# A change to a kernel

A Trainium2 kernel in raw Bass. Each change is traced through the code before it is run; then its result is given, and at the end why.

## The inputs

From the reference program:

~~~python
kernel_name = 'mk_flamingo_gated_d2_seqx_r8_46c3a9'
~~~

The reference program's inputs, by name, type and shape:

~~~text
x: float32 [16, 128, 256]
ctx_2048: float32 [16, 128, 256]
mask_Bx1x2048_fk1: float32 [16, 1, 256]
g_xattn: float32 [2]
g_ffn: float32 [2]
L0_xattn_Wq: float32 [128, 128]
L0_xattn_bq: float32 [128]
L0_xattn_Wk: float32 [128, 128]
L0_xattn_bk: float32 [128]
L0_xattn_Wv: float32 [128, 128]
L0_xattn_bv: float32 [128]
L0_ffn_gate_w: float32 [1024, 256]
L0_ffn_gate_b: float32 [1024]
L0_ffn_val_w: float32 [1024, 256]
L0_ffn_val_b: float32 [1024]
L0_ffn_out_w: float32 [256, 1024]
L0_ffn_out_b: float32 [256]
L1_xattn_q_w: float32 [256, 2048]
L1_xattn_q_b: float32 [2048]
L1_xattn_k_w: float32 [256, 2048]
L1_xattn_k_b: float32 [2048]
L1_xattn_v_w: float32 [256, 2048]
L1_xattn_v_b: float32 [2048]
L1_xattn_ki_w: float32 [256, 2048]
L1_xattn_ki_b: float32 [2048]
L1_xattn_vi_w: float32 [256, 2048]
L1_xattn_vi_b: float32 [2048]
L1_xattn_o_w: float32 [2048, 256]
L1_xattn_o_b: float32 [256]
L1_xattn_nq_s: float32 [2048]
L1_xattn_nkt_s: float32 [2048]
L1_xattn_nki_s: float32 [2048]
L1_ffn_positions: int32 [2, 128]
L1_ffn_ln1_w: float32 [256]
L1_ffn_ln2_w: float32 [256]
L1_ffn_q_w: float32 [3072, 256]
L1_ffn_kv_w: float32 [4160, 256]
L1_ffn_o_w: float32 [256, 2048]
L1_ffn_gate_w: float32 [16, 256]
L1_ffn_w1: float32 [16, 352, 256]
L1_ffn_w2: float32 [16, 256, 176]
L1_ffn_sh_gu_w: float32 [704, 256]
L1_ffn_sh_down_w: float32 [256, 352]
~~~

## The kernel

This version passes the check below. Parts that the changes do not touch are left out, as marked.

~~~python
import numpy as np
from contextlib import ExitStack
import concourse.bass as bass
from concourse import mybir
from concourse.bass import ds
F32 = mybir.dt.float32
F32R = mybir.dt.float32r
BF16 = mybir.dt.bfloat16
ALU = mybir.AluOpType
ACT = mybir.ActivationFunctionType
AX = mybir.AxisListType
P = 128
BATCHES, TOKENS, DIM = 16, 128, 256
# ... lines 14 to 20 left out
ROUND = 12582912.0
class Scope:
# ... lines 23 to 29 left out
    def sb(self, name, shape, dt=F32):
        return self.stack.enter_context(self.nc.sbuf_tensor(f"{self.tag}_{name}", shape, dt))
    def ps(self, name, shape, dt=F32):
        return self.stack.enter_context(self.nc.psum_tensor(f"{self.tag}_{name}", shape, dt))
    def sem(self, name):
        self.sems.append(self.nc.alloc_semaphore(f"{self.tag}_{name}"))
        return self.sems[-1]
def after(eng, sem, value):
    if not (isinstance(value, int) and value <= 0):
        eng.wait_ge(sem, value)
# ... lines 40 to 50 left out
def make_resident(nc, stack, io):
    x = stack.enter_context(nc.sbuf_tensor("x_sb", [P, BATCHES, DIM], F32))
    ident = stack.enter_context(nc.sbuf_tensor("ident", [P, P], F32))
# ... lines 54 to 64 left out
def attend_channels(nc, res, io, gate):
    x_sb, ident = res["x"], res["ident"]
    with ExitStack() as stack:
# ... lines 68 to 89 left out
        xn = s.sb("xn", [P, 2, DIM])
# ... lines 91 to 110 left out
        add = s.sb("add", [P, DIM])
# ... lines 112 to 136 left out
        rden_ready, x_done = s.sem("rden_ready"), s.sem("x_done")
        heads = nc.dram_tensor("a_heads", (2, 2, P, DIM), F32, kind="Internal").ap()
        U = A_HEADS
        ALL = BATCHES * U
        FIRST = 4
        SLOTS = range(-U, ALL + 4 * U)
# ... lines 143 to 189 left out
        with nc.Block() as block:
            @block.sync
            def _(sp):
                lo, rest = slice(0, FIRST), slice(FIRST, BATCHES)
                sp.dma_start(x_sb[:, lo, :], io["x"][lo].rearrange("b p n -> p b n")).then_inc(ld_x[0], 16)
# ... lines 195 to 198 left out
                sp.dma_start(x_sb[:, rest, :], io["x"][rest].rearrange("b p n -> p b n")).then_inc(ld_x[1], 16)
                sp.dma_start(g[:, :], gate.broadcast_to([P, 1])).then_inc(ld_g, 16)
# ... lines 201 to 234 left out
            def _(pool):
# ... lines 236 to 241 left out
                def centre(b):
# ... lines 243 to 246 left out
                    pool.tensor_tensor(xm[:, b % 2, :], xn[:, b % 2, :], tm[:, b, :], ALU.mult).then_inc(xm_ready, 1)
# ... lines 248 to 262 left out
                def close(b):
# ... lines 264 to 266 left out
                    pool.tensor_tensor(add[:, :], num[:, b % 2, :], rden[:, :], ALU.mult).then_inc(x_done, 1)
                    pool.wait_ge(x_done, 3 * b + 1)
                    pool.tensor_tensor(add[:, :], add[:, :], tgm[:, b % 2, :], ALU.mult).then_inc(x_done, 1)
                    pool.wait_ge(x_done, 3 * b + 2)
                    pool.tensor_tensor(x_sb[:, b, :], x_sb[:, b, :], add[:, :], ALU.add).then_inc(x_done, 1)
# ... lines 272 to 289 left out
            def _(act):
                lo, rest = slice(0, FIRST), slice(FIRST, BATCHES)
                act.dma_start(tm[:, lo, :].rearrange("p b n -> p (b n)"),
                              io["mask"][:, 0:FIRST * DIM].broadcast_to([P, FIRST * DIM])).then_inc(ld_m[0], 16)
# ... lines 294 to 302 left out
                act.activation(wh[:, :], wraw[:, :], ACT.Copy).then_inc(w_hi, 1)
                act.wait_ge(ld_b, 32)
                act.activation(bhi[:, :], braw[:, :], ACT.Copy).then_inc(b_hi, 1)
                act.wait_ge(ld_e, 16)
                act.activation(mhi[:, :], mraw[:, :], ACT.Copy).then_inc(m_hi, 1)
                def normal_x(b):
                    act.wait_ge(nbias_ready, 2 if b >= FIRST else 1)
                    after(act, xm_ready, b - 1)
                    act.activation(xn[:, b % 2, :], x_sb[:, b, :], ACT.Identity, scale=rstd[:, b:b + 1],
                                   bias=nbias[:, b:b + 1]).then_inc(xn_ready, 1)
# ... lines 313 to 317 left out
                def round_piece(b, kind, part):
# ... lines 319 to 324 left out
                    act.activation(hi[:, part, :, :], proj[bank_of(b, kind, part)][:, :, :], ACT.Copy).then_inc(hi_s, 1)
                def read_v(b):
# ... lines 327 to 329 left out
                    act.activation(vT[:, b % A_BUFS, :, :, 0:A_HD],
                                   proj[bank_of(b, "v", 0)][:, :, 0:P].rearrange("p t (h d) -> p t h d", h=A_HEADS),
                                   ACT.Copy).then_inc(v_ready, 1)
                def read_maxima(b):
# ... lines 334 to 337 left out
                    act.activation(mT[:, b % 2, :], s1[use % S1_BANKS][0:A_HEADS, 0, :], ACT.Copy, scale=-1.0)\
                        .then_inc(mT_ready, 1)
                def gated_mask(b):
                    act.wait_ge(ld_m[b >= FIRST], 16)
                    after(act, x_done, 3 * (b - 2) + 2)
                    act.activation(tgm[:, b % 2, :], tm[:, b, :], ACT.Copy, scale=tg[:, 0:1]).then_inc(tgm_ready, 1)
                def exponential(w):
# ... lines 345 to 349 left out
                    act.activation(prob[:, w % PR, :, :], s2[w % 2][:, :, :], ACT.Exp, scale=1.0 / A_ROOT)\
                        .then_inc(prob_ready, 1)
                def copy_out(b, half):
# ... lines 353 to 355 left out
                    act.activation(osb[:, b % 2, 2 * half:2 * half + 2, :], out[:, :, :], ACT.Copy)\
                        .then_inc(out_copied, 1)
                for t in SLOTS:
# ... lines 359 to 374 left out
            def _(pe):
# ... lines 376 to 454 left out
                for t in SLOTS:
# ... lines 456 to 473 left out
            def _(dve):
                def statistics(a, b, base):
                    for n in range(a, b):
                        dve.bn_stats(stats[:, n, :], x_sb[:, n, :]).then_inc(ln_own, 1)
# ... lines 478 to 490 left out
                dve.tensor_tensor(wl[:, :], wraw[:, :], wh[:, :].bitcast(F32), ALU.subtract).then_inc(w_lo, 1)
# ... lines 492 to 512 left out
                def take_max(b, u):
# ... lines 514 to 517 left out
                    dve.tensor_reduce(mx[:, b % 2, :, h], s1[s1_use(b, u) % S1_BANKS][:, :, :], AX.X, ALU.max)\
                        .then_inc(max_ready, 1)
                def invert(b, k):
                    c = slice(P * k, P * k + P)
                    dve.wait_ge(moved[b % 2], 32 * (b // 2 + 1))
                    after(dve, x_done, 3 * (b - 1) + 1)
                    dve.reciprocal(rden[:, c], den[:, b % 2, c]).then_inc(rden_ready, 1)
                for t in SLOTS:
# ... lines 526 to 534 left out
                dve.wait_ge(x_done, 3 * BATCHES)
def bit_linear_ffn(nc, res, gate_w, val_w, out_w, bias, bias_part, out_b, gate, blank_rows):
    x_sb, ident = res["x"], res["ident"]
    HID = 4 * DIM
# ... lines 539 to 544 stand in the diff
        tmp = s.sb("tmp", [P, 3, KT * HID])
        junk = s.sb("junk", [P, KT * HID])
        back = s.sb("back", [P, 1])
        wq = s.sb("wq", [P, 3, KT * HID], BF16)
        braw = s.sb("braw", [3, 2, HID])
        bpart = s.sb("bpart", [3, 1])
        bcoef = s.sb("bcoef", [3, 2])
        bneg = s.sb("bneg", [3, 2, HID], F32R)
        brow = s.sb("brow", [P, 2, HID], F32R)
# ... lines 554 to 564 left out
        gwt = s.sb("gwt", [P, 1])
# ... lines 566 to 570 left out
        xn = s.sb("xn", [P, BATCHES, DIM])
        gx = s.sb("gx", [P, BATCHES])
        rx = s.sb("rx", [P, BATCHES])
        sx = s.sb("sx", [P, BATCHES])
        sc = s.sb("sc", [P, 2, BATCHES])
        sparts = [s.sb(f"sparts{k}", [P, 2, n]) for k, n in enumerate((FIRST, BATCHES - FIRST))]
        sT = [s.sb(f"sT{k}", [2 * n, P]) for k, n in enumerate((FIRST, BATCHES - FIRST))]
        sraw = s.sb("sraw", [3, BATCHES * P])
        srow = s.sb("srow", [P, BATCHES * P], F32R)
        xr = s.sb("xr", [P, 2, DIM])
# ... lines 581 to 601 stand in the diff
        wabs_ready, w_psum, w_own, rgw_ready = (s.sem(n) for n in ("wabs_r", "w_psum", "w_own", "rgw_r"))
        rounded, clipped, weights_ready = (s.sem(n) for n in ("rounded", "clipped", "weights_r"))
        coef_ready = s.sem("coef_r")
        bneg_ready, brow_ready, sc_ready, gwt_ready = (s.sem(n) for n in ("bneg_r", "brow_r", "sc_r", "gwt_r"))
        xr_ready, xq_ready, xT_psum, xT_ready = (s.sem(n) for n in ("xr_r", "xq_r", "xT_psum", "xT_r"))
        g_psum, v_psum, silu_ready, h_ready = (s.sem(n) for n in ("g_psum", "v_psum", "silu_r", "h_r"))
# ... lines 608 to 614 stand in the diff
        def part_of(n):
            return 1 if n < FIRST else 2
        with nc.Block() as block:
            @block.sync
            def _(sp):
                for k, w in enumerate((gate_w, val_w, out_w)):
                    sp.dma_start(raw[:, k, :], w).then_inc(ld_w[k], 16)
                sp.dma_start(braw[:, :, :].rearrange("p w n -> p (w n)"), bias).then_inc(ld_b, 16)
                sp.dma_start(bpart[:, :], bias_part).then_inc(ld_b, 16)
                sp.dma_start(g[:, :], gate.broadcast_to([P, 1])).then_inc(ld_b, 16)
                sp.dma_start(obb[:, :], out_b.broadcast_to([P, DIM])).then_inc(ld_b, 16)
                for k, (a, b) in enumerate(PARTS):
                    sp.wait_ge(sT_ready, k + 1)
# ... lines 628 to 633 stand in the diff
                pool.memset(ones[:, :], 1.0).then_inc(consts_ready, 1)
                pool.memset(back[:, :], ROUND).then_inc(consts_ready, 1)
                pool.tensor_copy(identb[:, :], ident[:, :]).then_inc(consts_ready, 1)
                pool.wait_ge(consts_ready, 4)
                for k, (a, b) in enumerate(PARTS):
                    pool.wait_ge(var_ready, k + 1)
                    pool.tensor_tensor(rstd[:, a:b], var[:, a:b], half[:, a:b], ALU.pow).then_inc(rstd_ready, 1)
                    if k == 0:
# ... lines 642 to 650 stand in the diff
                    act.wait_ge(ld_w[k], 16)
                    after(act, wabs_ready, k)
                    act.activation(junk[:, :], raw[:, k, :], ACT.Abs, accum_out=wabs[:, k:k + 1]).then_inc(wabs_ready, 1)
                def split_scale(k):
                    a, b = PARTS[k]
                    act.wait_ge(sx_ready, k + 1)
                    act.activation(sparts[k][:, 0, :].bitcast(F32R), sx[:, a:b], ACT.Copy).then_inc(s_hi, 1)
                def scale_rows(k):
                    a, b = PARTS[k]
                    act.wait_ge(ld_s, 48 * (k + 1))
                    act.wait_ge(rows_blank, 2)
                    act.activation(srow[0:3, P * a:P * b], sraw[:, P * a:P * b], ACT.Copy).then_inc(srow_ready, 1)
# ... lines 663 to 669 stand in the diff
                    act.activation(tmp[:, k, :], raw[:, k, :], ACT.Identity, scale=rgw[:, k:k + 1], bias=back[:, 0:1])\
                        .then_inc(rounded, 1)
                def negated_bias(k):
                    act.wait_ge(coef_ready, k + 1)
                    act.activation(bneg[:, k, :], braw[:, k, :], ACT.Copy, scale=bcoef[:, k:k + 1]).then_inc(bneg_ready, 1)
                def rounded_x(n):
                    act.wait_ge(sx_ready, part_of(n))
                    act.wait_ge(consts_ready, 4)
                    after(act, xq_ready, n - 1)
                    act.activation(xr[:, n % 2, :], xn[:, n, :], ACT.Identity, scale=sx[:, n:n + 1], bias=back[:, 0:1])\
                        .then_inc(xr_ready, 1)
                def turned_x(n):
                    act.wait_ge(xT_psum, n + 1)
                    after(act, v_psum, 2 * (n - 2))
                    act.activation(xqT[:, n % 3, :, :], xT_ps[:, :, :], ACT.Copy).then_inc(xT_ready, 1)
                def silu(n, c):
                    if c == 0:
                        act.wait_ge(sc_ready, part_of(n))
                    act.wait_ge(g_psum, 2 * n + c + 1)
                    after(act, h_ready, 2 * (n - 1) + c + 1)
                    act.activation(gs[:, HALF * c:HALF * c + HALF], gv[c][:, :], ACT.Silu, scale=sc[:, 0, n:n + 1])\
                        .then_inc(silu_ready, 1)
                def rounded_h(n, c):
# ... lines 693 to 699 stand in the diff
                    after(act, o_psum, n)
                    act.activation(hqT[:, :, :], hT_ps[:, :, :], ACT.Copy).then_inc(hT_ready, 1)
                absolute(0)
                split_scale(0)
                rounded_x(0)
                absolute(1)
                turned_scale(0)
# ... lines 707 to 719 stand in the diff
                scaled_weights(1)
                negated_bias(1)
                scale_rows(0)
                absolute(2)
                act.wait_ge(tanh_ready, 1)
                act.activation(obt[:, :], obb[:, :], ACT.Copy, scale=tg[:, 0:1]).then_inc(obt_ready, 1)
                rounded_x(2)
                turned_x(1)
                act.activation(warm[:, :], back[:, :], ACT.Silu).then_inc(warm_done, 1)
                split_scale(1)
                for n in SLOTS:
                    if known(n + 1):
                        silu(n + 1, 0)
                        silu(n + 1, 1)
                    if n == -1:
# ... lines 735 to 749 stand in the diff
                    pe.wait_ge(consts_ready, 4)
                    pe.wait_ge(wabs_ready, k + 1)
                    after(pe, w_own, 2 * k)
                    pe.matmul(w_ps[:, k:k + 1], ones[:, :], wabs[:, k:k + 1], start=True, stop=True).then_inc(w_psum, 1)
                def turn_scale(k):
                    a, b = PARTS[k]
# ... lines 756 to 762 stand in the diff
                    after(pe, xT_ready, n)
                    for k in range(KT):
                        mm = pe.transpose(xT_ps[:, k, :], xq[:, n % 2, P * k:P * k + P], identb[:, :])
                    mm.then_inc(xT_psum, 1)
                def branch(n, w):
# ... lines 768 to 770 left out
                    for c in range(2):
                        o = gv[2 * w + c]
                        after(pe, (silu_ready, h_ready)[w], 2 * (n - 1) + c + 1)
                        for k in range(KT):
                            col = HID * k + HALF * c
                            pe.matmul(o[:, :], xqT[:, n % 3, k, :], wq[:, w, col:col + HALF],
                                      start=(k == 0), stop=False)
                        if c == 0:
                            pe.wait_ge(srow_ready, part_of(n))
# ... lines 780 to 787 left out
                        mm = pe.transpose(hT_ps[:, k, :], hq[:, P * k:P * k + P], identb[:, :])
                    mm.then_inc(hT_psum, 1)
                def project(n):
                    pe.wait_ge(hT_ready, n + 1)
# ... lines 792 to 800 stand in the diff
                turn_scale(0)
                weight_sum(1)
                for n in SLOTS:
                    if known(n + 1):
# ... lines 805 to 807 left out
                    if known(n + 2):
                        branch(n + 2, 0)
                    if known(n - 1):
                        project(n - 1)
                    if known(n + 3):
# ... lines 813 to 815 left out
                    if known(n):
                        turn_h(n)
            @block.vector
            def _(dve):
                def statistics(a, b):
                    base = 2 * a
                    for n in range(a, b):
                        dve.bn_stats(stats[:, n, :], x_sb[:, n, :]).then_inc(ln_own, 1)
# ... lines 824 to 828 left out
                def normalise(k):
                    a, b = PARTS[k]
                    dve.wait_ge(rstd_ready, k + 1)
                    for n in range(a, b):
                        dve.tensor_scalar(xn[:, n, :], x_sb[:, n, :], mv[:, n, 0:1], rstd[:, n:n + 1],
                                          ALU.subtract, ALU.mult).then_inc(xn_ready, 1)
                    dve.wait_ge(xn_ready, b)
                    dve.tensor_reduce(gx[:, a:b], xn[:, a:b, :], AX.X, ALU.max, apply_absolute_value=True)\
# ... lines 837 to 842 left out
                    dve.tensor_scalar(sx[:, a:b], rx[:, a:b], 127.0, None, ALU.mult).then_inc(sx_ready, 1)
                def scale_rest(k):
                    a, b = PARTS[k]
                    dve.wait_ge(s_hi, k + 1)
                    dve.wait_ge(sx_ready, k + 1)
                    dve.tensor_tensor(sparts[k][:, 1, :], sx[:, a:b], sparts[k][:, 0, :], ALU.subtract).then_inc(s_lo, 1)
                def weight_scale(k):
                    dve.wait_ge(w_psum, k + 1)
                    dve.tensor_scalar(gw[:, k:k + 1], w_ps[:, k:k + 1], 1.0 / (DIM * HID), 1e-5, ALU.mult, ALU.max)\
# ... lines 852 to 855 left out
                def clip_weights(k):
                    dve.wait_ge(rounded, k + 1)
                    dve.tensor_scalar(tmp[:, k, :], tmp[:, k, :], ROUND - 1.0, ROUND + 1.0, ALU.max, ALU.min)\
                        .then_inc(clipped, 1)
                    dve.wait_ge(clipped, k + 1)
                    dve.tensor_scalar(wq[:, k, :], tmp[:, k, :], ROUND, None, ALU.subtract).then_inc(weights_ready, 1)
# ... lines 862 to 865 left out
                def bias_rows(k):
                    dve.wait_ge(bneg_ready, k + 1)
                    dve.wait_ge(rows_blank, 2)
                    dve.scalar_tensor_tensor(brow[0:3, k, :], braw[:, k, :], rgw[0:3, k:k + 1], bneg[:, k, :].bitcast(F32),
                                             ALU.mult, ALU.add).then_inc(brow_ready, 1)
                def token_scales(k):
                    a, b = PARTS[k]
                    dve.wait_ge(w_own, 4)
                    dve.wait_ge(sx_ready, k + 1)
                    dve.tensor_scalar(sc[:, 0, a:b], gx[:, a:b], gw127[:, 0:1], None, ALU.mult)
                    dve.tensor_scalar(sc[:, 1, a:b], gx[:, a:b], gw127[:, 1:2], None, ALU.mult).then_inc(sc_ready, 1)
                def quantise_x(n):
                    dve.wait_ge(xr_ready, n + 1)
                    after(dve, xT_psum, n - 1)
                    dve.tensor_scalar(xq[:, n % 2, :], xr[:, n % 2, :], ROUND, 127.0, ALU.subtract, ALU.min)\
                       .then_inc(xq_ready, 1)
                def hidden(n, c):
# ... lines 883 to 902 stand in the diff
                    after(dve, hT_psum, n)
                    dve.tensor_scalar(hq[:, cols], hr[:, cols], ROUND, 127.0, ALU.subtract, ALU.min).then_inc(hq_ready, 1)
                def add_out(n):
# ... lines 906 to 912 stand in the diff
                normalise(0)
                scale_rest(0)
                weight_scale(0)
                bias_coefficient(0)
# ... lines 917 to 929 left out
                dve.wait_ge(w_own, 6)
                dve.wait_ge(tanh_ready, 1)
                dve.tensor_tensor(gwt[:, :], gw[:, 2:3], tg[:, :], ALU.mult).then_inc(gwt_ready, 1)
                dve.wait_ge(gwt_ready, 1)
# ... lines 934 to 949 stand in the diff
HEADS, HD = 16, 128
INNER = HEADS * HD
GB = 4
# ... lines 953 to 956 left out
def prepare_tokens(nc, x_sb, ident, xn, xTh, xTl, eps, weight=None, centre=False, fetch=None, saved=None):
    with ExitStack() as stack:
# ... lines 959 to 965 left out
        turned = [s.ps(f"turned{k}", [P, KT, 2, P]) for k in range(4)]
# ... lines 967 to 970 left out
        with nc.Block() as block:
            @block.sync
            def _(sp):
                if weight is not None:
                    sp.dma_start(wb[:, :], weight.broadcast_to([P, DIM])).then_inc(ld, 16)
# ... lines 976 to 986 left out
            def _(pe):
                for m in range(PAIRS):
                    pe.wait_ge(xn_ready, 2 * m + 2)
                    after(pe, lo_ready, m - 3)
                    for b in range(2):
                        for k in range(KT):
                            mm = pe.transpose(turned[m % 4][:, k, b, :], xn[:, 2 * m + b, P * k:P * k + P], ident[:, :])
                    mm.then_inc(turned_psum, 1)
            @block.scalar
            def _(act):
                for m in range(PAIRS):
                    act.wait_ge(turned_psum, m + 1)
                    act.activation(xTh[:, :, 2 * P * m:2 * P * m + 2 * P],
                                   turned[m % 4][:, :, :, :].rearrange("p k b t -> p k (b t)"), ACT.Copy)\
                        .then_inc(hi_ready, 1)
            @block.vector
            def _(dve):
                def statistics(n):
                    for b in range(BATCHES):
                        dve.bn_stats(stats[:, b, :], x_sb[:, b, :]).then_inc(own, 1)
# ... lines 1007 to 1011 left out
                if centre:
# ... lines 1013 to 1016 left out
                    for b in range(BATCHES):
                        dve.tensor_scalar(x_sb[:, b, :], x_sb[:, b, :], mv[:, b, 0:1], rstd[:, b:b + 1],
                                          ALU.subtract, ALU.mult).then_inc(own, 1)
# ... lines 1020 to 1031 left out
                def normalise(b):
                    if weight is None:
                        dve.tensor_scalar(xn[:, b, :], x_sb[:, b, :], mv[:, b, 0:1], rstd[:, b:b + 1],
                                          ALU.subtract, ALU.mult).then_inc(xn_ready, 1)
                    else:
                        dve.scalar_tensor_tensor(xn[:, b, :], x_sb[:, b, :], rstd[:, b:b + 1], wb[:, :],
# ... lines 1038 to 1040 left out
                for m in range(PAIRS):
# ... lines 1042 to 1045 left out
                    cols = slice(2 * P * m, 2 * P * m + 2 * P)
                    dve.tensor_tensor(xTl[:, :, cols], turned[m % 4][:, :, :, :].rearrange("p k b t -> p k (b t)"),
                                      xTh[:, :, cols].bitcast(F32), ALU.subtract).then_inc(lo_ready, 1)
def row_norms(nc, ident, xn, xTh, xTl, cTh, cTl, rqs, nrqs, rkb, wT, ctx_sb, raw, loads, x_sb, ob, g):
    with ExitStack() as stack:
        s = Scope(nc, stack, "r")
        GW = DIM + 2
        ORDER = (1, 0)
        gh = s.sb("gh", [P, 2, KT, GW], F32R)
# ... lines 1055 to 1066 left out
        g_ps = [s.ps(f"g{k}", [P, GW]) for k in range(2)]
        bb_ps = s.ps("bb_ps", [P, 2])
        y_ps = [s.ps(f"y{k}", [P, GW]) for k in range(2)]
        b_ps = [s.ps(f"b{k}", [P, P]) for k in range(2)]
        ld_w, ld_c, ld_ct, ld_b = loads
        tg = s.sb("tg", [P, 1])
        tanh_ready, ob_ready, x_done = s.sem("tanh_ready"), s.sem("ob_ready"), s.sem("x_done")
# ... lines 1074 to 1079 left out
        with nc.Block() as block:
# ... lines 1081 to 1089 left out
            def _(act):
# ... lines 1091 to 1093 left out
                act.activation(cTh[:, :, :], raw[:, :, :], ACT.Copy).then_inc(c_hi, 1)
                for n, w in enumerate(ORDER):
                    for k in range(KT):
                        act.wait_ge(g_psum, KT * n + k + 1)
                        act.activation(gh[:, w, k, :], g_ps[k][:, :], ACT.Copy).then_inc(g_hi, 1)
                for b in range(BATCHES):
                    act.wait_ge(b_psum, b + 1)
                    act.activation(rkb[:, b, :], b_ps[b % 2][:, :], ACT.Copy).then_inc(rkb_ready, 1)
            @block.tensor
            def _(pe):
# ... lines 1104 to 1115 left out
                for m, w in enumerate(ORDER):
# ... lines 1117 to 1120 left out
                    for b in range(BATCHES):
                        y = y_ps[n % 2]
                        cols = slice(P * b, P * b + P)
                        after(pe, y_read, 2 * (n - 1))
                        for k in range(KT):
                            pe.matmul(y[:, :], th[:, k, cols], gh[:, w, k, :], start=(k == 0), stop=False)
                            pe.matmul(y[:, :], th[:, k, cols], gl[:, w, k, :], start=False, stop=False)
                            mm = pe.matmul(y[:, :], tl[:, k, cols], gh[:, w, k, :], start=False, stop=(k == KT - 1))
# ... lines 1129 to 1135 left out
            def _(dve):
# ... lines 1137 to 1139 left out
                dve.tensor_reduce(bsum[:, :], bsq[:, :, :], AX.X, ALU.add).then_inc(bsum_ready, 1)
# ... lines 1141 to 1143 left out
                for b in range(BATCHES):
                    dve.tensor_tensor(x_sb[:, b, :], x_sb[:, b, :], ob[:, :], ALU.add).then_inc(x_done, 1)
                dve.wait_ge(c_hi, 1)
                dve.tensor_tensor(cTl[:, :, :], raw[:, :, :], cTh[:, :, :].bitcast(F32), ALU.subtract).then_inc(c_lo, 1)
                for m, w in enumerate(ORDER):
                    for k in range(KT):
                        dve.wait_ge(g_hi, KT * m + k + 1)
                        dve.tensor_tensor(gl[:, w, k, :], g_ps[k][:, :], gh[:, w, k, :].bitcast(F32), ALU.subtract)\
# ... lines 1152 to 1183 left out
                dve.wait_ge(x_done, BATCHES)
# ... lines 1185 to 1205 left out
def attend_tokens(nc, tag, x_sb, ident, q_parts, kv_parts, first, cols, gate, rowmul, rqs, nrqs):
    normed = cols is not None
    QC = 4 * HD
    with ExitStack() as stack:
# ... lines 1210 to 1256 left out
        def known(t):
            return not isinstance(t, int) or 0 <= t < UNITS * QUADS
# ... lines 1259 to 1265 left out
        with nc.Block() as block:
            @block.sync
            def _(sp):
                if normed:
                    sp.dma_start(allb[:, :, :], cols).then_inc(ld_b, 16)
                    sp.dma_start(g[:, :], gate.broadcast_to([P, 1])).then_inc(ld_b, 16)
# ... lines 1272 to 1293 left out
            def _(act):
# ... lines 1295 to 1297 left out
                def split_qk(i, h):
# ... lines 1299 to 1304 left out
                    act.activation(wqkv_h[:, 0:2, :, c], raw_qk[:, :, :, c], ACT.Copy).then_inc(wqk_hi, 1)
# ... lines 1306 to 1310 left out
                def split_o(i, h):
# ... lines 1312 to 1316 left out
                    act.activation(wo_h[:, h, :], raw_vo[:, DIM * h:DIM * h + DIM], ACT.Copy).then_inc(wo_hi, 1)
# ... lines 1318 to 1326 left out
                def exponentials(t, k):
                    g_, p = k // 4, k % 2
                    act.wait_ge(nb_ready, t + 1)
                    for b in range(GB):
                        r = GB * g_ + b
                        ins = act.activation(prob[:, p, b, :], prob[:, p, b, :], ACT.Exp, bias=nb[:, p, b:b + 1],
                                             scale=rqs[:, r:r + 1], accum_out=sums[:, p, b:b + 1])
                    ins.then_inc(exp_ready, 1)
                def copy_pT(t, k):
                    act.wait_ge(pT_psum, t + 1)
                    after(act, oT_psum, t - 1)
                    act.activation(pT[:, k % 2, :, :], pT_ps[:, :, :], ACT.Copy).then_inc(pT_ready, 1)
                def round_oT(t, k):
                    act.wait_ge(oT_psum, t + 1)
                    after(act, acc_psum, t - 1)
                    if normed:
                        ins = act.activation(oT_h[:, k % 2, :, :], oT_ps[:, :, :], ACT.Identity,
                                             bias=bv[:, k % 4:k % 4 + 1])
# ... lines 1345 to 1374 left out
            def _(pool):
                def split_v(i):
                    pool.wait_ge(wv_hi, i + 1)
                    pool.tensor_tensor(wqkv_l[:, 2, :, :], raw_vo[:, :].rearrange("p (k c) -> p k c", k=KT),
                                       wqkv_h[:, 2, :, :].bitcast(F32), ALU.subtract).then_inc(wv_lo, 1)
# ... lines 1380 to 1489 left out
            def _(dve):
# ... lines 1491 to 1542 left out
                def shift(t, k):
# ... lines 1544 to 1550 left out
                    dve.tensor_reduce(mx[:, p, :], prob[:, p, :, :], AX.X, ALU.max).then_inc(mx_ready, 1)
# ... lines 1552 to 1565 left out
                def add_group(i, k):
# ... lines 1567 to 1569 left out
                    dve.tensor_tensor(x_sb[:, b, :], x_sb[:, b, :], acc[:, :, :], ALU.add).then_inc(x_added, 1)
# ... lines 1571 to 1608 left out
def text_free_attention(nc, res, ctx_in, ctxT, wqT, wkT, w, cols, key_norm, out_b, gate):
    x_sb, ident = res["x"], res["ident"]
    with ExitStack() as stack:
# ... lines 1612 to 1620 left out
        with ExitStack() as inner:
            i = Scope(nc, inner, "ci")
            xn = i.sb("xn", [P, BATCHES, DIM])
# ... lines 1624 to 1629 left out
            def fetch(sp):
# ... lines 1631 to 1634 left out
                sp.dma_start(ob[:, :], out_b.broadcast_to([P, DIM])).then_inc(ld_b, 16)
                sp.dma_start(g[:, :], gate.broadcast_to([P, 1])).then_inc(ld_b, 16)
# ... lines 1637 to 1642 left out
QHD = 192
PAIRS_ALL = BATCHES * TOKENS * TOPK
SLOT_TILES = PAIRS_ALL // P + EXPERTS - 1
META = 2 * EXPERTS
ROW = DIM + META
# ... lines 1648 to 1654 left out
TABLE = 80
PLANE = BATCHES * TOKENS
PLANES = 2
Y_BUFS = 4
class ExpertWeights:
# ... lines 1660 to 1676 left out
    def split_lo(self, dve, big, e):
        c = 2 * W_COLS * e
        dve.wait_ge(self.w_hi, e + 1)
        dve.tensor_tensor(big[:, c + W_COLS:c + 2 * W_COLS], self.raw[:, e % RAW_BUFS, :],
                          big[:, c:c + W_COLS].bitcast(F32), ALU.subtract).then_inc(self.w_lo, 1)
def sort_and_share(nc, x_sb, ident, first, big, ln2, gate_w, gu_w, down_w, consts, gate, slots, filled):
# ... lines 1683 to 1696 left out
    with ExitStack() as stack:
# ... lines 1698 to 1757 left out
        with nc.Block() as block:
            @block.sync
            def _(sp):
                sp.dma_start(wb[:, :], ln2.broadcast_to([P, DIM])).then_inc(ld_n, 16)
# ... lines 1762 to 1764 left out
                sp.dma_start(g[:, :], gate.broadcast_to([P, 1])).then_inc(ld_t, 16)
# ... lines 1766 to 1774 left out
            def _(pool):
# ... lines 1776 to 1787 left out
                pool.wait_ge(filled, 32)
# ... lines 1789 to 1875 left out
            def _(act):
# ... lines 1877 to 1881 left out
                def round_hid(t):
# ... lines 1883 to 1885 left out
                    act.activation(hid_h[r, t % 2, :], hid[r, t % 2, :], ACT.Copy).then_inc(hid_hi, 1)
                act.wait_ge(ld_g, 16)
                act.activation(gw[:, :, 0, :], raw_g[:, :, :], ACT.Copy).then_inc(gw_hi, 1)
                for m in range(PAIRS):
                    act.wait_ge(turned_psum, m + 1)
                    act.activation(xTh[:, :, 2 * P * m:2 * P * m + 2 * P],
                                   turned[m % 4][:, :, :, :].rearrange("p k b t -> p k (b t)"), ACT.Copy).then_inc(x_hi, 1)
                act.wait_ge(ld_s, 32)
                act.activation(gu_hf, raw_gu[:, :], ACT.Copy).then_inc(sh_hi, 1)
# ... lines 1895 to 1912 left out
            def _(dve):
# ... lines 1914 to 1921 left out
                def rest_x(m):
                    dve.wait_ge(x_hi, m + 1)
                    cols = slice(2 * P * m, 2 * P * m + 2 * P)
                    dve.tensor_tensor(xTl[:, :, cols], turned[m % 4][:, :, :, :].rearrange("p k b t -> p k (b t)"),
                                      xTh[:, :, cols].bitcast(F32), ALU.subtract).then_inc(x_lo, 1)
                def hidden(t):
                    p, r = t % 2, slice(0, width(t % SH_TILES))
                    dve.wait_ge(silu_ready, t + 1)
                    dve.wait_ge(u_psum, t + 1)
                    after(dve, hid_lo, t - 1)
                    dve.tensor_tensor(hid[r, p, :], silu[r, p, :], u_ps[p][r, :], ALU.mult).then_inc(hid_ready, 1)
# ... lines 1933 to 2044 left out
def routed_experts(nc, x_sb, ident, first, big, before, slots, results, out):
    X_BUFS, D_BUFS = 6, 8
    with ExitStack() as stack:
# ... lines 2048 to 2067 left out
        xT_psum, x_hi, x_lo = s.sem("xT_psum"), s.sem("x_hi"), s.sem("x_lo")
# ... lines 2069 to 2085 left out
        with nc.Block() as block:
# ... lines 2087 to 2205 left out
            def _(dve):
# ... lines 2207 to 2222 left out
                def hidden(t):
                    dve.wait_ge(silu_ready, t + 1)
                    dve.wait_ge(picked, t + 1)
                    after(dve, hT_psum, t - 1)
                    dve.scalar_tensor_tensor(hid[:, t % 2, :], silu[:, t % 2, :], wd[:, t % D_BUFS, 0:1],
                                             gu_ps[t % 2][:, EXPERT_HID:2 * EXPERT_HID], ALU.mult, ALU.mult)\
                       .then_inc(hid_ready, 1)
# ... lines 2230 to 2258 left out
def expert_layer(nc, res, w, ln1, gate_w, ln2, gu_w, down_w, expert_w, expert_d, consts, slots, results, filled, gate, out):
    x_sb, ident = res["x"], res["ident"]
    before = nc.dram_tensor("x_before", (BATCHES, TOKENS, DIM), F32, kind="Internal").ap()
    scale = float(QHD) ** -0.5
    with ExitStack() as inner:
# ... lines 2264 to 2271 left out
        with nc.Block() as block:
# ... lines 2273 to 2276 left out
            def _(pool):
# ... lines 2278 to 2281 left out
                pool.affine_select(out=causal[:, :, :], in_=causal[:, :, :], compare_op=ALU.is_ge,
                                   fill=-1.0e9 / scale, base=0, pattern=[[0, GB], [-1, TOKENS]],
                                   channel_multiplier=1).then_inc(blank, 1)
        quads = QuadWeights(nc, inner, "dw", w, None)
        with nc.sbuf_tensor("d_xn1", [P, BATCHES, DIM], F32) as xn:
# ... lines 2287 to 2295 left out
def gated_layers(nc, io, out):
    with ExitStack() as stack:
        res = make_resident(nc, stack, io)
        s = Scope(nc, stack, "fill")
        filled = s.sem("filled")
        slots = nc.dram_tensor("slot_rows", (TABLE * P, ROW), F32, kind="Internal").ap()
        results = nc.dram_tensor("slot_results", (PLANES * PLANE + Y_BUFS * P, DIM), F32, kind="Internal").ap()
# ... lines 2303 to 2398 left out
~~~

## The check

Each version is built for the chip and then run in the instruction-level simulator with its race detector on. The run must end, and the outputs must be finite and agree with the reference within bounds. A version can fail by a data race, a semaphore race, a deadlock, NaN or inf, wrong values, a read of memory that it has not written, or a refusal by the build. The simulator fills memory that was never written with NaN and refuses most reads of bytes that still belong to an earlier tile. The race detector takes semaphore waits and drains, with what follows from them, as order. Queue order serves between TensorE's matmuls and transposes, except in the row-tile case below; on another engine it does not order a compute instruction's write after an earlier compute instruction's read, whatever the distance. It also counts as data races, when nothing orders them, two engines on one PSUM bank and 32-partition quadrant, reads included; two matmuls from different row tiles of one tiling mode into one bank and quadrant; and two Pool instructions in which different Q7 cores both read or both write the same 16 partitions, the cores being counted from each operand's start partition. A wait on an engine's compute instruction covers its earlier compute instructions. Most reads of SBUF or PSUM bytes last written under another tensor's name are refused, padding included.

## Change 1, to the kernel above

~~~diff
--- before.py
+++ after.py
@@ -539,6 +539,7 @@
     HT = HID // P
     HALF = HID // 2
     FIRST = 4
+    POOLED = 4
     with ExitStack() as stack:
         s = Scope(nc, stack, "b")
         raw = s.sb("raw", [P, 3, KT * HID])
@@ -581,21 +582,21 @@
         xq = s.sb("xq", [P, 2, DIM], BF16)
         xqT = s.sb("xqT", [P, 3, KT, P], BF16)
         gs = s.sb("gs", [P, HID])
-        h = s.sb("h", [P, HID])
+        h = s.sb("h", [P, 2, HID])
         gh = s.sb("gh", [P, 3])
         hr = s.sb("hr", [P, HID])
         hq = s.sb("hq", [P, HID], BF16)
         hqT = s.sb("hqT", [P, HT, P], BF16)
-        so = s.sb("so", [P, 2])
+        so = s.sb("so", [P, 3])
         gv = [s.ps(f"gv{k}", [P, HALF]) for k in range(4)]
         hT_ps = s.ps("hT", [P, HT, P], BF16)
         xT_ps = s.ps("xT", [P, KT, P], BF16)
-        o_ps = s.ps("o", [P, DIM])
-        w_ps = s.ps("w", [P, 4])
+        w_ps = s.ps("w", [P, DIM])
+        o_ps = [s.ps("o", [P, DIM]), w_ps]
         ld_w = [s.sem(f"ld_w{k}") for k in range(3)]
         ld_b, ld_s = s.sem("ld_b"), s.sem("ld_s")
         consts_ready, tanh_ready, obt_ready, warm_done = (s.sem(n) for n in ("consts", "tanh", "obt_r", "warm_d"))
-        rows_blank = s.sem("rows_blank")
+        rows_blank, xr_own = s.sem("rows_blank"), s.sem("xr_own")
         ln_own, var_ready, rstd_ready, xn_ready = (s.sem(n) for n in ("ln_own", "var_r", "rstd_r", "xn_r"))
         gx_own, sx_ready, s_hi, s_lo = (s.sem(n) for n in ("gx_own", "sx_r", "s_hi", "s_lo"))
         sT_psum, sT_ready, srow_ready = (s.sem(n) for n in ("sT_psum", "sT_r", "srow_r"))
@@ -608,7 +609,7 @@
         gh_own, gh_ready, so_ready = (s.sem(n) for n in ("gh_own", "gh_r", "so_r"))
         hr_ready, hq_ready, hT_psum, hT_ready = (s.sem(n) for n in ("hr_r", "hq_r", "hT_psum", "hT_r"))
         o_psum, x_biased, x_done = (s.sem(n) for n in ("o_psum", "x_biased", "x_done"))
-        SLOTS = range(-3, BATCHES + 1)
+        SLOTS = range(-3, BATCHES + 2)
         PARTS = ((0, FIRST), (FIRST, BATCHES))
         def known(n):
             return 0 <= n < BATCHES
@@ -628,6 +629,13 @@
                     for row, lo in enumerate((0, 1, 0)):
                         sp.dma_start(sraw[row:row + 1, P * a:P * b].rearrange("o (b t) -> o b t", t=P),
                                      sT[k][lo * (b - a):lo * (b - a) + b - a, :]).then_inc(ld_s, 16)
+                slots, results, fill, filled = blank_rows
+                sp.dma_start(slots.rearrange("(u r) n -> u r n", r=Y_BUFS * P),
+                             fill.unsqueeze(0).broadcast_to([TABLE // Y_BUFS, Y_BUFS * P, ROW])).then_inc(filled, 16)
+                zeroed = PLANES * PLANE + Y_BUFS * P
+                sp.dma_start(results.rearrange("(u r) n -> u r n", r=Y_BUFS * P),
+                             fill[:, 0:DIM].unsqueeze(0).broadcast_to([zeroed // (Y_BUFS * P), Y_BUFS * P, DIM]))\
+                  .then_inc(filled, 16)
             @block.gpsimd
             def _(pool):
                 pool.memset(half[:, :], -0.5).then_inc(consts_ready, 1)
@@ -642,9 +650,23 @@
                         pool.memset(srow[:, :].bitcast(F32), 0.0).then_inc(rows_blank, 1)
                         pool.memset(brow[:, :, :].bitcast(F32), 0.0).then_inc(rows_blank, 1)
                 pool.wait_ge(obt_ready, 1)
-                for n in range(BATCHES):
+                def biased(n):
                     pool.wait_ge(xn_ready, n + 1)
                     pool.tensor_tensor(x_sb[:, n, :], x_sb[:, n, :], obt[:, :], ALU.add).then_inc(x_biased, 1)
+                def quantised(n):
+                    pool.wait_ge(sx_ready, part_of(n))
+                    pool.wait_ge(xq_ready, n)
+                    pool.tensor_scalar(xr[:, n % 2, :], xn[:, n, :], sx[:, n:n + 1], ROUND, ALU.mult, ALU.add)\
+                        .then_inc(xr_own, 1)
+                    pool.wait_ge(xr_own, n - POOLED + 1)
+                    pool.wait_ge(xT_psum, n - 1)
+                    pool.tensor_scalar(xq[:, n % 2, :], xr[:, n % 2, :], ROUND, 127.0, ALU.subtract, ALU.min)\
+                        .then_inc(xq_ready, 1)
+                for n in range(POOLED):
+                    biased(n)
+                for n in range(POOLED, BATCHES):
+                    quantised(n)
+                    biased(n)
             @block.scalar
             def _(act):
                 def absolute(k):
@@ -663,7 +685,7 @@
                 def turned_scale(k):
                     a, b = PARTS[k]
                     act.wait_ge(sT_psum, k + 1)
-                    act.activation(sT[k][:, :], o_ps[0:2 * (b - a), 0:P], ACT.Copy).then_inc(sT_ready, 1)
+                    act.activation(sT[k][:, :], o_ps[0][0:2 * (b - a), 0:P], ACT.Copy).then_inc(sT_ready, 1)
                 def scaled_weights(k):
                     act.wait_ge(rgw_ready, k + 1)
                     act.wait_ge(consts_ready, 4)
@@ -693,7 +715,7 @@
                     cols = slice(HALF * c, HALF * c + HALF)
                     act.wait_ge(gh_ready, n + 1)
                     after(act, hq_ready, 2 * (n - 1) + c + 1)
-                    act.activation(hr[:, cols], h[:, cols], ACT.Identity, scale=gh[:, 2:3], bias=back[:, 0:1])\
+                    act.activation(hr[:, cols], h[:, n % 2, cols], ACT.Identity, scale=gh[:, 2:3], bias=back[:, 0:1])\
                         .then_inc(hr_ready, 1)
                 def turned_h(n):
                     act.wait_ge(hT_psum, n + 1)
@@ -707,13 +729,6 @@
                 scaled_weights(0)
                 rounded_x(1)
                 act.wait_ge(ld_b, 64)
-                slots, results, fill, filled = blank_rows
-                act.dma_start(slots.rearrange("(u r) n -> u r n", r=Y_BUFS * P),
-                              fill.unsqueeze(0).broadcast_to([TABLE // Y_BUFS, Y_BUFS * P, ROW])).then_inc(filled, 16)
-                zeroed = PLANES * PLANE + Y_BUFS * P
-                act.dma_start(results.rearrange("(u r) n -> u r n", r=Y_BUFS * P),
-                              fill[:, 0:DIM].unsqueeze(0).broadcast_to([zeroed // (Y_BUFS * P), Y_BUFS * P, DIM]))\
-                   .then_inc(filled, 16)
                 act.activation(tg[:, :], g[:, :], ACT.Tanh).then_inc(tanh_ready, 1)
                 negated_bias(0)
                 turned_x(0)
@@ -735,15 +750,15 @@
                         scaled_weights(2)
                         turned_scale(1)
                         scale_rows(1)
-                    if known(n + 4) and n >= -1:
-                        rounded_x(n + 4)
+                    if known(n - 1):
+                        turned_h(n - 1)
                     if known(n):
                         rounded_h(n, 0)
                         rounded_h(n, 1)
+                    if n == -1:
+                        rounded_x(3)
                     if known(n + 3) and n >= -1:
                         turned_x(n + 3)
-                    if known(n):
-                        turned_h(n)
             @block.tensor
             def _(pe):
                 def weight_sum(k):
@@ -756,7 +771,7 @@
                     pe.wait_ge(s_hi, k + 1)
                     pe.wait_ge(s_lo, k + 1)
                     after(pe, sT_ready, k)
-                    pe.transpose(o_ps[0:2 * (b - a), 0:P], sparts[k][:, :, :].rearrange("p k b -> p (k b)"),
+                    pe.transpose(o_ps[0][0:2 * (b - a), 0:P], sparts[k][:, :, :].rearrange("p k b -> p (k b)"),
                                  ident[:, :]).then_inc(sT_psum, 1)
                 def turn_x(n):
                     pe.wait_ge(xq_ready, n + 1)
@@ -792,9 +807,9 @@
                     if n == 0:
                         pe.wait_ge(weights_ready, 3)
                         pe.wait_ge(sT_ready, 2)
-                    after(pe, x_done, n)
+                    after(pe, x_done, n - 1)
                     for k in range(HT):
-                        mm = pe.matmul(o_ps[:, :], hqT[:, k, :], wq[:, 2, DIM * k:DIM * k + DIM],
+                        mm = pe.matmul(o_ps[n % 2][:, :], hqT[:, k, :], wq[:, 2, DIM * k:DIM * k + DIM],
                                        start=(k == 0), stop=(k == HT - 1))
                     mm.then_inc(o_psum, 1)
                 weight_sum(0)
@@ -883,20 +898,20 @@
                     cols = slice(HALF * c, HALF * c + HALF)
                     if c == 0:
                         dve.wait_ge(sc_ready, part_of(n))
-                        after(dve, hr_ready, 2 * n)
+                        after(dve, hr_ready, 2 * (n - 1))
                     dve.wait_ge(silu_ready, 2 * n + c + 1)
                     dve.wait_ge(v_psum, 2 * n + c + 1)
-                    dve.scalar_tensor_tensor(h[:, cols], gv[2 + c][:, :], sc[:, 1, n:n + 1], gs[:, cols],
+                    dve.scalar_tensor_tensor(h[:, n % 2, cols], gv[2 + c][:, :], sc[:, 1, n:n + 1], gs[:, cols],
                                              ALU.mult, ALU.mult).then_inc(h_ready, 1)
                 def largest(n):
                     dve.wait_ge(h_ready, 2 * n + 2)
-                    dve.tensor_reduce(gh[:, 0:1], h[:, :], AX.X, ALU.max, apply_absolute_value=True).then_inc(gh_own, 1)
+                    dve.tensor_reduce(gh[:, 0:1], h[:, n % 2, :], AX.X, ALU.max, apply_absolute_value=True).then_inc(gh_own, 1)
                     dve.wait_ge(gh_own, 2 * n + 1)
                     dve.tensor_scalar(gh[:, 1:2], gh[:, 0:1], 1e-5, 1.0 / 127.0, ALU.max, ALU.mult).then_inc(gh_own, 1)
                     dve.wait_ge(gh_own, 2 * n + 2)
                     dve.reciprocal(gh[:, 2:3], gh[:, 1:2]).then_inc(gh_ready, 1)
-                    after(dve, x_done, n - 1)
-                    dve.tensor_tensor(so[:, n % 2:n % 2 + 1], gh[:, 1:2], gwt[:, :], ALU.mult).then_inc(so_ready, 1)
+                    after(dve, x_done, n - 2)
+                    dve.tensor_tensor(so[:, n % 3:n % 3 + 1], gh[:, 1:2], gwt[:, :], ALU.mult).then_inc(so_ready, 1)
                 def quantise_h(n, c):
                     cols = slice(HALF * c, HALF * c + HALF)
                     dve.wait_ge(hr_ready, 2 * n + c + 1)
@@ -906,7 +921,7 @@
                     dve.wait_ge(so_ready, n + 1)
                     dve.wait_ge(o_psum, n + 1)
                     dve.wait_ge(x_biased, n + 1)
-                    dve.scalar_tensor_tensor(x_sb[:, n, :], o_ps[:, :], so[:, n % 2:n % 2 + 1], x_sb[:, n, :],
+                    dve.scalar_tensor_tensor(x_sb[:, n, :], o_ps[n % 2][:, :], so[:, n % 3:n % 3 + 1], x_sb[:, n, :],
                                              ALU.mult, ALU.add).then_inc(x_done, 1)
                 statistics(*PARTS[0])
                 statistics(*PARTS[1])
@@ -934,16 +949,16 @@
                 for n in SLOTS[2:]:
                     if known(n):
                         largest(n)
-                    if known(n - 1):
-                        add_out(n - 1)
-                    if known(n + 3):
+                    if known(n + 1):
+                        hidden(n + 1, 0)
+                        hidden(n + 1, 1)
+                    if known(n - 2):
+                        add_out(n - 2)
+                    if 0 <= n + 3 < POOLED:
                         quantise_x(n + 3)
                     if known(n):
                         quantise_h(n, 0)
                         quantise_h(n, 1)
-                    if known(n + 1):
-                        hidden(n + 1, 0)
-                        hidden(n + 1, 1)
                     if n == -1:
                         clip_weights(2)
                 dve.wait_ge(x_done, BATCHES)
~~~

### Trace

1. Hunks in order.
- POOLED = 4.
- h becomes [P, 2, HID], so becomes [P, 3], w_ps grows to [P, DIM], o_ps is a list [o, w_ps], and semaphore xr_own is new.
- SLOTS ends at 17.
- The two fill DMAs move from the ACT queue to sync, on `filled`.
- Pool gets biased/quantised, writing xr and xq with xr_own and xq_ready.
- turned_scale and turn_scale name o_ps[0].
- rounded_h reads h[:, n % 2].
- ACT loop: turned_h(n - 1) moves ahead of rounded_h, and rounded_x runs only for 3.
- project uses o_ps[n % 2] and x_done n - 1.
- hidden/largest/add_out are reindexed.
- DVE loop: hidden moves up, add_out(n - 2), quantise_x only below 4.

2. Space and PSUM. h adds 4096 bytes per partition. The printed tensors of this scope come to about 149 KiB with the new h, x_sb and ident adding about 17 KiB, so the growth looks small against about 208 KiB. PSUM still has eight tensors: four gv of 2 KiB, hT of 2 KiB, xT, w, o. The Trainium skill gives eight banks of 2 KiB. Each new output is 256 fp32, 1 KiB, within a bank. If tensors were packed without bank padding, the old xT, o and w would have shared a bank while PE writes xT and DVE reads w unordered, so the passing version rests on one bank each. The count is unchanged.

3. w_ps as o_ps[1]: can project(1) write while DVE still reads weight sums? The first odd project is 1, on PE after project(0), which holds `pe.wait_ge(weights_ready, 3)`. That third increment comes from clip_weights(2), after `rounded` 3, which needs scaled_weights(2) and rgw_ready 3, hence weight_scale(2). The DVE reads are earlier on that engine and are covered. project begins with start=True, so the stale sums are overwritten. For o_ps[0], `pe.wait_ge(sT_ready, 2)` covers ACT's reads.

4. Later reuse of o_ps. project(2) waits x_done >= 1, so add_out(0) has read bank o. project(3) waits 2, so add_out(1) has read w_ps. project(15) waits 14, covering add_out(13). In each case the reader two back is done.

5. xq_ready now has two incrementers; can a wait be met by the wrong one? DVE increments for n = 0..3: quantise_x(2) at slot -1, quantise_x(3) at slot 0, and 0 and 1 before the loop, as the old loop also started at 2. Pool's quantised(4) waits `xq_ready, n` = 4 before its first increment. So 1..4 are DVE and 5..16 Pool, in strict succession. ACT's remaining waits on it are at most 2; PE's turn_x(n) waits n + 1. No mixing.

6. Pool buffers. n = 4 writes xr[0], last read by DVE quantise_x(2): xq_ready >= 4 covers it. n = 6 writes xr[0] after Pool's own read at n = 4: xq_ready >= 6 covers it. The xr read after write: `xr_own, n - POOLED + 1` is 1 at n = 4, 12 at n = 15, matching the increments. xq[0] at n = 4 was read by turn_x(2): xT_psum >= 3. sx and xn: sx_ready 2 follows normalise(1) on DVE. Operands are all SBUF at partition 0, so Pool's PSUM ban and the core-to-core hazard stay out. The multiply then add replaces a single-rounding fma; a tie could flip rarely, by one quantisation step, which is no systematic error.

7. Pool's biased. biased(0..3) run after obt_ready; biased(4) follows quantised(4). add_out(4) at DVE slot 6 waits x_biased 5. quantised(4) needs xT_psum 3, from slot -1 of PE. No loop back through add_out.

8. h double buffer. hidden(2) at slot 1 writes h[0]; its readers are largest(0), drained by gh_own 2, and ACT rounded_h(0), needing hr_ready 2: `2 * (n - 1)` = 2. hidden(15) waits 28, which covers rounded_h(13) in h[1]. hidden(1) has no hr wait, and h[1] is fresh. rounded_h(n) reads after gh_ready n + 1, itself after h_ready 2n + 2. largest(n) reads h[n % 2], both halves written.

9. gh and so. The reciprocal of largest(1) overwrites gh[2], read by rounded_h(0): quantise_h(0) in DVE slot 0 already waited hr_ready 2. gh[1] is read by so(0) on DVE; wait gh_own 3 on a later DVE instruction covers that read. so(3) writes column 0, read by add_out(0): x_done >= 1, met at slot 2 before largest(3) in slot 3. Live columns at slot n are n-2, n-1, n, which fits three.

10. Start-up cycle? DVE slot -1 now does hidden(0) before quantise_x(2). hidden(0) needs silu(0), first in ACT slot -1, and branch(0, 1). PE's slot -1 is branch(0, 1), presumably within lines 805-807, which are left out; then branch(1, 0), needing silu(0); then turn_x(2), needing xq_ready 3, which follows hidden(0). ACT's scaled_weights(2), turned_scale(1), rounded_x(3) (xq_ready 2) come after silu(0); turned_x(2) waits turn_x(2). clip_weights(2) waits scaled_weights(2). No cycle in the printed order.

11. Middle slot n = 5. PE: branch(6,1) needs h_ready from hidden(5), DVE slot 4; branch(7,0) needs silu(6), ACT slot 5; project(4) needs turned_h(4), second in ACT slot 5, whose hT_psum 5 is PE slot 4 and o_psum 4 is project(3) of slot 4; x_done 3 is add_out(2), DVE slot 4. turn_x(8) needs Pool quantised(8), which needs xT_psum 7. turn_h(5) needs quantise_h(5), which needs rounded_h(5), which needs largest(5). DVE's hidden(6) needs silu(6) and branch(6,1); add_out(3) needs o_psum 4 from slot 4. Everything points to earlier work.

12. The tail. ACT and PE at slot 16 do turned_h(15) and project(15); DVE slot 16 does add_out(14), slot 17 add_out(15), so x_done reaches 16 for the last wait. turned_h(0) starts at slot 1, so all sixteen run. rounded_x runs for 0, 1, 2 and 3, matching four xr_ready waits.

13. hT_ps: turn_h(n) at PE slot n follows project(n - 1), which waited hT_ready n, so ACT has read it. hqT: turned_h(n) waits o_psum n.

14. Fill DMAs. Both still add 16 to `filled`, total 32, matching the later `pool.wait_ge(filled, 32)`. They sit after the sraw DMAs on sync, so scale_rows is not held up. ACT keeps `act.wait_ge(ld_b, 64)` before tanh. The shapes are 20 x 512 and 9 x 512 rows. HWDGE serves SP and ACT alike, and the descriptors stay far under the 65,535 per engine that the Trainium skill names.

15. Weighing: no fault found in printed lines. The riskiest new access is project(1) writing w_ps, closed by `pe.wait_ge(weights_ready, 3)`; next is Pool's xr write, closed by `pool.wait_ge(xq_ready, n)`. Residual doubt lies in left-out lines around branch and start-up. The forecast is that the version should pass.

Verdict before the run: it passes the check (chance of passing: 87 in 100).

### Result

The version passed the check. It also gave the right result on a Trainium2 chip.

## Why change 1 passed

A near version failed with a data race:

~~~text
RaceCondition: Single-core race (core 0)
READ(b_xr) without proper synchronization with prior op WRITE(b_xr) which is Pool instruction #175, but this READ is only synchronized with Pool instructions through #167.
Prior Instruction I-5940 :  PL TensorScalarPtr wait:S[b_xq_r]>=4 out=[dt.float32@b_xr_set+256:[[512, 128], [1, 256]]] in=[dt.float32@b_xn_set+1280:[[4096, 128], [1, 256]], dt.float32@b_sx_set+5:[[16, 128], [1, 1]], 12582912] op0=AluOpType.mult reverse0=False op1=AluOpType.add reverse1=False apply_transpose=False is_tensor_scalar_addr=False is_scalar_tensor_tensor=False is_tensor_tensor_scan=False negate_second_output=False  update:S[b_xr_r]++1
[cut]
~~~

From that version to this one (the hunks that bear on the fault; 4 others are left out):

~~~diff
--- before.py
+++ after.py
@@ -592,10 +592,10 @@
         hT_ps = s.ps("hT", [P, HT, P], BF16)
         xT_ps = s.ps("xT", [P, KT, P], BF16)
-        o_ps = s.ps("o", [P, 2, DIM])
-        w_ps = s.ps("w", [P, 4])
+        w_ps = s.ps("w", [P, DIM])
+        o_ps = [s.ps("o", [P, DIM]), w_ps]
         ld_w = [s.sem(f"ld_w{k}") for k in range(3)]
         ld_b, ld_s = s.sem("ld_b"), s.sem("ld_s")
         consts_ready, tanh_ready, obt_ready, warm_done = (s.sem(n) for n in ("consts", "tanh", "obt_r", "warm_d"))
-        rows_blank = s.sem("rows_blank")
+        rows_blank, xr_own = s.sem("rows_blank"), s.sem("xr_own")
         ln_own, var_ready, rstd_ready, xn_ready = (s.sem(n) for n in ("ln_own", "var_r", "rstd_r", "xn_r"))
         gx_own, sx_ready, s_hi, s_lo = (s.sem(n) for n in ("gx_own", "sx_r", "s_hi", "s_lo"))
@@ -656,8 +656,8 @@
                 def quantised(n):
                     pool.wait_ge(sx_ready, part_of(n))
-                    pool.wait_ge(xq_ready, n - 1)
+                    pool.wait_ge(xq_ready, n)
                     pool.tensor_scalar(xr[:, n % 2, :], xn[:, n, :], sx[:, n:n + 1], ROUND, ALU.mult, ALU.add)\
-                        .then_inc(xr_ready, 1)
-                    pool.wait_ge(xr_ready, n + 1)
+                        .then_inc(xr_own, 1)
+                    pool.wait_ge(xr_own, n - POOLED + 1)
                     pool.wait_ge(xT_psum, n - 1)
                     pool.tensor_scalar(xq[:, n % 2, :], xr[:, n % 2, :], ROUND, 127.0, ALU.subtract, ALU.min)\
~~~

The easiest place to break was the hand-over of `xr` and `xq_ready` from ACT and DVE to Pool. `pool.wait_ge(xq_ready, n)` keeps it right. At n = 4 it needs all four DVE increments, `quantise_x(0)` to `quantise_x(3)`, before Pool adds its first. Every later value is then one fixed Pool increment, and both `xr` slots are free.

The near version waited `n - 1`. Pool could run `quantised(4)` after three DVE increments and supply the fourth itself. I-5940 is `quantised(5)`: `b_xr_set+256` is slot 1, `b_sx_set+5` is n = 5, and it waits `S[b_xq_r]>=4`. That value could be three DVE increments plus Pool's one, so slot 1 could be overwritten before `quantise_x(3)` read it.

The message cuts off the reader. Likely it is that DVE read, in `quantise_x(3)`.

`xr_own` takes Pool's increments off `xr_ready`. The rule, a wait gives the intended order only if no other increments can meet it, follows from the code and the message.

The trace in hindsight. The forecast was right. Step 5 decided it: DVE gives `xq_ready` 1 to 4, Pool 5 to 16, in strict succession; step 6 added the `xr` slots and the `xr_own` counts 1 to 12. Steps 5, 7 and 10 leaned on left-out lines: `quantise_x(0)` and `quantise_x(1)` before the loop, and the placing of `turn_x` and `branch`; step 10 said "presumably". The result settles that doubt, the start-up order, the SBUF total and PSUM placement of step 2, and the possible rounding tie of step 6 for this check's inputs and the chip run.

To carry over. When part of a loop moves to another engine but keeps incrementing the old semaphore, check that the new engine's first wait needs every increment of the old one, and give its private write-to-read order a semaphore of its own.
